# A change to a kernel

A Trainium2 kernel in raw Bass. Each change is traced through the code before it is run; then its result is given, and at the end why.

## The inputs

From the reference program:

~~~python
kernel_name = 'mk_xattn_seq_d2_seqx_r4_ddf4c1'
~~~

The reference program's inputs, by name, type and shape:

~~~text
x: float32 [4, 512, 256]
ctx_768: float32 [4, 1601, 192]
L0_xattn_Wq1: float32 [256, 1024]
L0_xattn_Wk1: float32 [256, 1024]
L0_xattn_Wv1: float32 [256, 1024]
L0_xattn_Wo1: float32 [1024, 256]
L0_xattn_bo1: float32 [256]
L0_xattn_Wq2: float32 [256, 1024]
L0_xattn_Wk2: float32 [192, 1024]
L0_xattn_Wv2: float32 [192, 1024]
L0_xattn_Wo2: float32 [1024, 256]
L0_xattn_bo2: float32 [256]
L0_xattn_Wp: float32 [256, 2048]
L0_xattn_bp: float32 [2048]
L0_xattn_Wf: float32 [1024, 256]
L0_xattn_bf: float32 [256]
L0_xattn_g1: float32 [256]
L0_xattn_b1: float32 [256]
L0_xattn_g2: float32 [256]
L0_xattn_b2: float32 [256]
L0_xattn_g3: float32 [256]
L0_xattn_b3: float32 [256]
L1_xattn_sq_w: float32 [256, 256]
L1_xattn_sk_w: float32 [256, 256]
L1_xattn_sv_w: float32 [256, 256]
L1_xattn_so_w: float32 [256, 256]
L1_xattn_so_b: float32 [256]
L1_xattn_cq_w: float32 [256, 256]
L1_xattn_ck_w: float32 [192, 256]
L1_xattn_cv_w: float32 [192, 256]
L1_xattn_co_w: float32 [256, 256]
L1_xattn_co_b: float32 [256]
L1_xattn_n1_g: float32 [256]
L1_xattn_n1_b: float32 [256]
L1_xattn_n2_g: float32 [256]
L1_xattn_n2_b: float32 [256]
L1_xattn_n3_g: float32 [256]
L1_xattn_n3_b: float32 [256]
L1_xattn_n4_g: float32 [256]
L1_xattn_n4_b: float32 [256]
L1_xattn_f1_w1: float32 [256, 1024]
L1_xattn_f1_b1: float32 [1024]
L1_xattn_f1_w2: float32 [1024, 256]
L1_xattn_f1_b2: float32 [256]
L1_xattn_f2_w1: float32 [256, 1024]
L1_xattn_f2_b1: float32 [1024]
L1_xattn_f2_w2: float32 [1024, 256]
L1_xattn_f2_b2: float32 [256]
~~~

## The kernel

This version passes the check below. Parts that the changes do not touch are left out, as marked.

~~~python
from contextlib import ExitStack
import concourse.bass as bass
from concourse import mybir
F32 = mybir.dt.float32
F32R = mybir.dt.float32r
ALU = mybir.AluOpType
ACT = mybir.ActivationFunctionType
AX = mybir.AxisListType
P = 128
B = 4
NQ = 512
DIM = 256
KT = DIM // P
CTX = 192
CROWS = 2 * P
CREST = CTX - P
SC = 1601
SCP = SC + 1
HEADS = 16
FF = 1024
FT = FF // P
EPS = 1e-5
BANK = 512
class Attention:
    def __init__(self, name, layer, keys, cross):
        self.name, self.layer, self.keys, self.cross = name, layer, keys, cross
# ... lines 27 to 31 left out
        self.NG = B * self.groups_b
# ... lines 33 to 41 left out
    def chunk_rows(self, c):
        return min(P, self.keys - c * P)
    def pair(self, cp):
        return [c for c in (2 * cp, 2 * cp + 1) if c < self.NC]
# ... lines 46 to 49 left out
VECTORS = [("L0_xattn_bo1", 2), ("L0_xattn_bo2", 2), ("L0_xattn_bp", 16), ("L0_xattn_bf", 2),
# ... lines 51 to 59 left out
NVEC = _n
def words(ap):
    return ap.bitcast(F32) if ap.dtype == F32R else ap
class Program:
    def __init__(self, nc, ins, out, keep):
        self.nc, self.ins, self.out, self.keep = nc, ins, out, keep
        self.phase_sems, self.old_sems, self.handles, self.old_handles = ExitStack(), ExitStack(), [], []
        def dram(name, shape, dt):
            return nc.dram_tensor(name, shape, dt, kind="Internal").ap()
# ... lines 69 to 82 left out
    def sbuf(self, name, shape, dt):
        return self.keep.enter_context(self.nc.sbuf_tensor(name, shape, dt))
    def sem(self, name):
        handle = self.phase_sems.enter_context(self.nc.semaphore(name))
        self.handles.append(handle)
        return handle
    def start_phase(self):
        self.old_sems.close()
        self.old_sems, self.old_handles = self.phase_sems, self.handles
        self.phase_sems, self.handles = ExitStack(), []
    def clear_old(self, pool):
        for handle in self.old_handles:
            pool.sem_clear(handle)
    def vcol(self, name, t):
        at = VEC_AT[name] + t
        return self.vec[:, at:at + 1]
def setup_phase(pr):
# ... lines 100 to 102 left out
    with ExitStack() as st:
        block = st.enter_context(nc.Block())
        @block.sync
        def _(sp):
            sp.dma_start(pr.vec[:], pr.ins["vec"]).then_inc(vec_loaded, 16)
            sp.wait_ge(vec_loaded, 16)
        @block.gpsimd
        def _(pool):
            nc.gpsimd.memset(pr.ones[:], 1.0)
            nc.gpsimd.memset(pr.mean_ones[:], 1.0 / DIM)
            nc.gpsimd.memset(pr.ident[:], 0.0).then_inc(const_step, 1)
            nc.gpsimd.memset(pr.den_pick[:], 0.0).then_inc(const_step, 1)
            pool.wait_ge(const_step, 2)
            nc.gpsimd.affine_select(out=pr.ident[:], in_=pr.ident[:], compare_op=ALU.not_equal, fill=1.0,
                                    base=0, pattern=[[-1, P]], channel_multiplier=1).then_inc(const_step, 1)
            nc.gpsimd.affine_select(out=pr.den_pick[:], in_=pr.den_pick[:], compare_op=ALU.not_equal, fill=1.0,
                                    base=-16, pattern=[[-32, 4]], channel_multiplier=1).then_inc(const_step, 1)
            pool.wait_ge(const_step, 4)
def project_phase(pr, name, after=None, ff=None, attn=None, x_in=None, x_out=None):
    nc = pr.nc
# ... lines 123 to 126 left out
    cross = a is not None and a.cross
# ... lines 128 to 131 left out
    NV = a.NC if attn else 0
    AHEAD = {("mean", 0), ("var", 0), ("scale", 0), ("shift", 0), ("after", 0), ("after", 1), ("residual", 0)}
# ... lines 134 to 161 left out
    def d_tiles(kind):
        return {"mean": 1, "var": 1, "q": 1, "k": 1, "out": 1, "gate": int(geglu)}.get(kind, 0)
    def a_tiles(kind):
        return {"gate": 1, "v": vhalf}.get(kind, 0)
    PRE = 2
    ND, NA = sum(d_tiles(k) for k, _ in order), sum(a_tiles(k) for k, _ in order)
    GR = 2 if geglu else 3
    NAB = 2 if after else 4
    NSPLIT = qt * (1 + len(kcols))
    SPL = 4
    VPL = 4 if cross and ff else 2
# ... lines 173 to 175 left out
    def ln_no(ln, b):
        return b * n_ln + ln
    def last_ln():
        return n_ln - 1
    def sem(what):
        return pr.sem(f"{name}_{what}")
# ... lines 182 to 187 left out
    HALVES = [slice(0, NQ // 2), slice(NQ // 2, NQ)]
# ... lines 189 to 195 left out
    with ExitStack() as st:
        def sb(what, shape, dt=F32):
            return st.enter_context(nc.sbuf_tensor(f"{name}_{what}", shape, dt))
        weights = []
        def weight(which, p, t, n):
            pair = [sb(f"{which}_{h}", [p, t, n], F32R) for h in ("hi", "lo")]
            weights.append((which, pair[0], pair[1], p, t, n))
            return pair
# ... lines 204 to 232 left out
        ps = st.enter_context(nc.psum_tensor(f"{name}_ps", [P, 8, BANK], F32))
        pieces, split_by = [], {}
        for which, hi, lo, p, t, n in weights:
# ... lines 236 to 252 left out
        NR = len(rooms)
        def raw_piece(i):
            p, t, n = pieces[i][3:6]
            return rooms[i % NR][0:p, 0:t * n].rearrange("p (t n) -> p t n", t=t)
        block = st.enter_context(nc.Block())
        def product3(out, w, wsl, y, ysl, kts):
            n = 0
            for kt in range(kts):
                for wi, yi in ((0, 0), (0, 1), (1, 0)):
                    last = nc.tensor.matmul(out, w[wi][(slice(None), kt) + wsl], y[yi][(slice(None), kt) + ysl],
                                            start=(n == 0), stop=(n == 3 * kts - 1))
                    n += 1
            return last
        def product5(out, x_, xsl, y, ysl):
            pairs = [(x_[0][:, 0], y[0][:, 0]), (x_[0][:, 0], y[1][:, 0]), (x_[1][:, 0], y[0][:, 0]),
                     (x_[0][:, 1], y[0][:, 1])]
            rest = (x_[0], y[1]) if x_ is not c else (x_[1], y[0])
            pairs.append(tuple(t[:, 1] for t in rest))
            for n, (p_, r_) in enumerate(pairs):
                last = nc.tensor.matmul(out, p_[:, xsl], r_[:, ysl], start=(n == 0), stop=(n == 4))
            return last
        def d_count(b, d):
            return PRE + b * ND + d if b is not None else d
        def k_place(m):
            c0, w = kcols[m % len(kcols)]
            return m // len(kcols), c0, w
        @block.sync
        def _(sp):
            def load_x(b):
                sp.dma_start(x_from[:], x_in[bass.ds(b, 1)].rearrange("b p t n -> (b p) t n")).then_inc(x_loaded, 16)
            def load_o(b):
                for h in range(2):
                    sp.dma_start(words(o[h][:]), pr.o[after[0].name][h][bass.ds(b * ko, ko)]
                                 .rearrange("g p n -> p g n")).then_inc(o_loaded, 16)
            def load_context(b):
                sp.dma_start(ctx_raw[:], pr.ins["ctx"][bass.ds(b, 1)].rearrange("b p t s -> (b p) t s"))\
                    .then_inc(ctx_loaded, 16)
            def rows_of(scr, b, m, c0, w):
                flat = scr.rearrange("(b g) r s -> b (g r) s", b=B)
                return flat[bass.ds(b, 1), m * P:(m + 1) * P, c0:c0 + w].rearrange("b r s -> (b r) s")
            def store_split(b, step, d, scr, m, c0, w):
                n = split_no[step]
                sp.wait_ge(d_read, 1 + d_count(b, d) + 1)
                for part, src in zip(scr, (sp_hi, sp_lo)):
                    sp.dma_start(rows_of(part, b, m, c0, w), words(src[:, n % SPL, 0:w]))\
                        .then_inc(split_stored[n % SPL], 16)
# ... lines 299 to 358 left out
        @block.gpsimd
        def _(pool):
            pr.clear_old(pool)
            if attn and a.layer == 1:
                pad = v_sb[:].rearrange("p s (h m) -> p (s h) m", m=32)
                nc.gpsimd.memset(pad[:, :, 16:32], 0.0).then_inc(pad_done, 1)
                pool.wait_ge(pad_done, 1)
                nc.gpsimd.memset(pad[:, :, 16:17], 1.0).then_inc(pad_done, 1)
        @block.tensor
        def _(pe):
            def element(b, steps):
                nxt = 0 if b is None else b + 1
                d = ac = 0
                def d_bank():
                    if b is not None:
                        pe.wait_ge(d_read, 1 + d_count(b, max(d - 3, 0)))
                    return ps[:, d % 4, :]
                def a_bank():
                    pe.wait_ge(a_read, 1 + b * NA + max(ac - NAB + 1, 0))
                    return ps[:, 4 + ac % NAB, :]
                def statistic(src):
                    out = d_bank()
                    for kt in range(KT):
                        last = nc.tensor.matmul(out, pr.mean_ones[:], src[:, kt, :],
                                                start=(kt == 0), stop=(kt == KT - 1))
                    last.then_inc(d_tile, 1)
                for kind, m in steps:
                    of = nxt if m == 0 else b
# ... lines 387 to 419 left out
                    elif kind in ("q", "k", "v"):
# ... lines 421 to 429 left out
                        elif kind == "k":
                            t, c0, w = k_place(m)
                            rows, cols, out = slice(t * P, (t + 1) * P), slice(c0, c0 + w), d_bank()[:, 0:w]
                            if cross:
                                last = product5(out, wk, rows, c, cols)
                            else:
                                last = product3(out, wk, (rows,), src, (cols,), KT)
                            last.then_inc(d_tile, 1)
                        else:
                            r = a.chunk_rows(m)
                            for hf in range(vhalf):
                                rows, cols = slice(m * P, m * P + r), slice(hf * vw, (hf + 1) * vw)
                                out = a_bank()[0:r, 0:vw]
                                if cross:
                                    last = product5(out, c, rows, wv, cols)
                                else:
                                    last = product3(out, src, (rows,), wv, (cols,), KT)
                                last.then_inc(a_tile, 1)
                                ac += 1
                            ac -= vhalf
# ... lines 450 to 456 left out
        def _(act):
            def element(b, steps):
                nxt = 0 if b is None else b + 1
                d = ac = 0
                def u_round(m):
                    if geglu:
                        act.wait_ge(d_read, 1 + d_count(b, m + 1))
                    else:
                        act.wait_ge(a_read, 1 + b * NA + m + 1)
                    nc.scalar.copy(u[0][:, m, :], uf[:, m % GR, :]).then_inc(u_hi, 1)
                for kind, m in steps:
# ... lines 468 to 476 left out
                    elif kind == "shift":
# ... lines 478 to 480 left out
                        for n, half in enumerate(HALVES):
                            act.wait_ge(scaled, 2 * ln_no(m, of) + n + 1)
                            for kt in range(KT):
                                last = nc.scalar.activation(z[m][0][:, kt, half], ud[:, kt, half], ACT.Identity,
                                                            bias=pr.vcol(ln_vectors[m][1], kt))
                            last.then_inc(z_hi_done, 1)
                    elif kind == "gate":
                        act.wait_ge(a_tile, b * NA + ac + 1)
# ... lines 489 to 532 left out
        def _(dve):
            def element(b, steps):
                nxt = 0 if b is None else b + 1
                d = 0
                def tile_here():
                    dve.wait_ge(d_tile, d_count(b, d) + 1)
                    return ps[:, d % 4, :]
                def u_low(m):
                    dve.wait_ge(u_hi, b * FT + m + 1)
                    nc.vector.tensor_tensor(u[1][:, m, :], uf[:, m % GR, :], u[0][:, m, :].bitcast(F32),
                                            ALU.subtract).then_inc(u_lo, 1)
                for kind, m in steps:
                    of = nxt if m == 0 else b
# ... lines 546 to 554 left out
                    elif kind == "mean":
                        mean = tile_here()
                        for half in HALVES:
                            for kt in range(KT):
                                last = nc.vector.tensor_tensor(xc[:, kt, half], x[:, kt, half], mean[:, half],
                                                               ALU.subtract)
                            last.then_inc(centred, 1)
                        dve.wait_ge(centred, 2 * ln_no(m, of) + 2)
                        dve.sem_inc(d_read, 1)
# ... lines 564 to 568 left out
                    elif kind == "scale":
                        for n, half in enumerate(HALVES):
                            dve.wait_ge(rooted, 2 * ln_no(m, of) + n + 1)
                            for kt in range(KT):
                                last = nc.vector.scalar_tensor_tensor(
                                    out=ud[:, kt, half], in0=xc[:, kt, half],
                                    scalar=pr.vcol(ln_vectors[m][0], kt), in1=dev[:, half],
                                    op0=ALU.mult, op1=ALU.mult)
                            last.then_inc(scaled, 1)
                    elif kind == "shift":
                        for n, half in enumerate(HALVES):
                            dve.wait_ge(z_hi_done, 2 * ln_no(m, of) + n + 1)
                            for kt in range(KT):
                                last = nc.vector.scalar_tensor_tensor(
                                    out=z[m][1][:, kt, half], in0=ud[:, kt, half],
                                    scalar=pr.vcol(ln_vectors[m][1], kt), in1=z[m][0][:, kt, half].bitcast(F32),
                                    op0=ALU.add, op1=ALU.subtract)
                        last.then_inc(z_done, 1)
                    elif kind == "gate":
                        if geglu:
# ... lines 589 to 591 left out
                            nc.vector.scalar_tensor_tensor(
                                out=uf[:, m % GR, :], in0=t, scalar=pr.vcol(ff[4], m), in1=gate[:, m % GR, :],
                                op0=ALU.add, op1=ALU.mult).then_inc(d_read, 1)
                        if m:
                            u_low(m - 1)
                    elif kind == "gate_end":
                        u_low(FT - 1)
                    elif kind == "context":
                        dve.wait_ge(ctx_hi_done, b + 1)
                        nc.vector.tensor_tensor(c[1][:], ctx_raw[:], c[0][:].bitcast(F32),
                                                ALU.subtract).then_inc(ctx_split, 1)
                    elif kind == "out":
                        nc.vector.scalar_tensor_tensor(out=x[:, m, :], in0=tile_here(), scalar=pr.vcol(ff[6], m),
                                                       in1=x[:, m, :], op0=ALU.add, op1=ALU.add)\
                            .then_inc(d_read, 1)
                    elif kind in ("q", "k"):
                        n, w = split_no[kind, m], NQ if kind == "q" else k_place(m)[2]
                        t = tile_here()
                        dve.wait_ge(hi_done, b * NSPLIT + n + 1)
                        nc.vector.tensor_tensor(sp_lo[:, n % SPL, 0:w], t[:, 0:w],
                                                sp_hi[:, n % SPL, 0:w].bitcast(F32), ALU.subtract)\
                            .then_inc(d_read, 1)
                    d += d_tiles(kind)
            dve.sem_inc(d_read, 1)
            dve.sem_inc(u_lo, 1)
            for i in range(len(pieces)):
                dve.wait_ge(w_hi, i + 1)
                hi, lo, stacked = pieces[i][1], pieces[i][2], pieces[i][6]
                if stacked:
                    nc.vector.tensor_tensor(hi[CREST:P], raw_piece(i)[CREST:P], hi[CREST:P].bitcast(F32),
                                            ALU.subtract).then_inc(w_split, 1)
                else:
                    nc.vector.tensor_tensor(lo, raw_piece(i), hi.bitcast(F32), ALU.subtract).then_inc(w_split, 1)
            dve.wait_ge(w_split, len(pieces))
            element(None, prologue)
            with dve.Fori(0, B - 1, 1) as b:
                element(b, order)
            element(B - 1, last_order)
def attend_narrow(pr, name, a):
    nc = pr.nc
    pr.start_phase()
    NC, KP, S, NB, NG = a.NC, a.kp, a.keys, a.NB, a.NG
    SLOTS = 3 if a.cross else 4
    RC = 4
    PAIRS = 2 * 4 * NB
    NI = 2 * PAIRS
    E = 4 * NC
    BANKS = 7
    LEAD = 4 if a.cross else 5
    OS = 3
    T = NG * NC
    HALF = NQ // 2
    LAST = a.chunk_rows(NC - 1)
    NV = 1 + (LAST < P)
    TURN_AT, INVERT_AT = NC + 2, NC + 4 if a.cross else NC + 3
    HIGH_AT = NC + 10 if a.cross else NC + 6
    def pairs_by(tau):
        return min(NG * PAIRS, -(-PAIRS * (NC + LEAD + tau + 1) // NC))
    def cut(tau):
        return (pairs_by(tau - 1) + pairs_by(tau) + 1) // 2
    def unit_of(p):
        return next(tau for tau in range(-1, T) if p < pairs_by(tau))
    def score_place(e):
        tau, j = e // 4, e % 4 // 2
        return e + 2 * (cut(tau) if j else pairs_by(tau - 1))
    unit_at = [unit_of(p) for p in range(NG * PAIRS)]
    def item_place(g):
        tau = unit_at[g // 2]
        return g + (0 if tau < 0 else 4 * tau + (2 if g // 2 < cut(tau) else 4))
    users = {score_place(e): (0, e) for e in range(4 * T)}
    users.update({item_place(g): (1, g) for g in range(2 * NG * PAIRS)})
    def by_turns(i):
        return not a.cross or i == NG - 1
    def sem(what):
        return pr.sem(f"{name}_{what}")
    loaded = [sem(f"loaded{s}") for s in range(SLOTS)]
    v_loaded = [sem(f"v_loaded{s}") for s in range(SLOTS)]
    fill_set, minus_set, filled, pad_set = sem("fill_set"), sem("minus_set"), sem("filled"), sem("pad_set")
    item_done, item_read, max_done, turned = sem("item_done"), sem("item_read"), sem("max_done"), sem("turned")
    max_stored, row_loaded = ([sem(f"{what}{n}") for n in range(2)] for what in ("max_stored", "row_loaded"))
    st_done, exp_done, pv_done, pv_copied = sem("st_done"), sem("exp_done"), sem("pv_done"), sem("pv_copied")
    den_loaded, inv_loaded = ([sem(f"{what}{s}") for s in range(OS)] for what in ("den_loaded", "inv_loaded"))
    inverted, inv_stored, divided = sem("inverted"), sem("inv_stored"), sem("divided")
    sums_turned, inv_turned = sem("sums_turned"), sem("inv_turned")
    o_hi_done, o_lo_done = sem("o_hi_done"), sem("o_lo_done")
    o_stored = [sem(f"o_stored{s}") for s in range(OS)]
    with ExitStack() as st:
        def sb(what, shape, dt=F32):
            return st.enter_context(nc.sbuf_tensor(f"{name}_{what}", shape, dt))
        kst = [sb(f"k_stack{s}", [P, 2, KP], F32R) for s in range(SLOTS)]
        qst = [sb(f"q_stack{s}", [P, 2, NQ], F32R) for s in range(SLOTS)]
        v = [sb(f"v{s}", [P, NC, P]) for s in range(SLOTS)]
        prob = sb("prob", [P, RC, 4, BANK])
        blk_max = sb("blk_max", [P, 2, 16, NB]) if NB > 1 else None
        row_max = sb("row_max", [P, 2, 32])
        row_turned = sb("row_turned", [P, 2, 32])
        o_full = sb("o_full", [P, OS, NQ])
        den, inv = sb("den", [P, OS, 16]), sb("inv", [P, OS, NQ])
        sums = sb("sums", [P, NQ])
        o_hi, o_lo = sb("o_hi", [P, OS, NQ], F32R), sb("o_lo", [P, OS, NQ], F32R)
        ring = st.enter_context(nc.psum_tensor(f"{name}_ring", [P, BANKS, BANK], F32))
        pv = st.enter_context(nc.psum_tensor(f"{name}_pv", [P, BANK], F32))
        block = st.enter_context(nc.Block())
        fill = prob[0:32].rearrange("p c h n -> p (c h n)")[:, 0:2 * KP].rearrange("p (j s) -> p j s", j=2)
        def item_of(g):
            i, m = divmod(g, NI)
            j, m = divmod(m, NI // 2)
            t, m = divmod(m, 2 * NB)
            return i, j, t, m // 2, m % 2
        @block.sync
        def _(sp):
            def load_kq(n):
                s = n % SLOTS
                if n >= SLOTS:
                    sp.wait_ge(st_done, (n - SLOTS + 1) * E)
                k_hi, k_lo = (t[n].rearrange("(j x) s -> x j s", j=2) for t in pr.k[a.name])
                q_hi, q_lo = (t[n].rearrange("(j x) s -> x j s", j=2) for t in pr.q[a.name])
                for part, (k_, q_) in enumerate(((k_hi, q_hi), (k_lo, q_hi), (k_hi, q_lo))):
                    sp.dma_start(words(kst[s][part:P:4]), k_).then_inc(loaded[s], 16)
                    sp.dma_start(words(qst[s][part:P:4]), q_).then_inc(loaded[s], 16)
            def load_v(n):
                s, vs, full = n % SLOTS, pr.v[a.name][n], NC - (LAST < P)
                if n >= SLOTS:
                    sp.wait_ge(pv_done, 2 * (n - SLOTS + 1) * NC)
                sp.dma_start(v[s][:, 0:full, :], vs[:, 0:full, :]).then_inc(v_loaded[s], 16)
                if full < NC:
                    sp.dma_start(v[s][0:LAST, full:NC, :], vs[0:LAST, full:NC, :]).then_inc(v_loaded[s], 16)
            def store_maxima(n):
                sp.wait_ge(turned, n + 1)
                if n >= 2:
                    sp.wait_ge(row_loaded[n % 2], 16 * (n // 2))
                sp.dma_start(pr.maxima[n % 2].rearrange("c (b i) -> b c i", b=4), row_turned[:, n % 2, :])\
                    .then_inc(max_stored[n % 2], 16)
            def load_maxima(n):
                sp.wait_ge(max_stored[n % 2], 16 * (n // 2 + 1))
                sp.dma_start(words(qst[n % SLOTS][63:P:64]),
                             pr.maxima[n % 2][0:16].rearrange("(r j t) i -> r j (t i)", r=2, j=2))\
                    .then_inc(row_loaded[n % 2], 16)
            def load_sums(n):
                if by_turns(n):
                    return
                sp.wait_ge(pv_copied, n + 1)
                sp.dma_start(den[:, n % OS, :], o_full[16:P:32, n % OS, :].rearrange("h (x i) -> h x i", x=32))\
                    .then_inc(den_loaded[n % OS], 16)
            def store_inverses(n):
                if by_turns(n):
                    return
                sp.wait_ge(inverted, n + 1)
                if n >= 2:
                    sp.wait_ge(inv_loaded[(n - 2) % OS], 16 * ((n - 2) // OS + 1))
                sp.dma_start(pr.inverse[n % 2][0:16].rearrange("c (y i) -> (c y) i", i=16), den[:, n % OS, :])\
                    .then_inc(inv_stored, 16)
            def load_inverses(n):
                if by_turns(n):
                    return
                sp.wait_ge(inv_stored, 16 * (n + 1))
                if n >= OS:
                    sp.wait_ge(divided, n - OS + 1)
                rows = pr.inverse[n % 2][0:16].rearrange("(h u c) i -> h u (c i)", h=4, u=1)
                sp.dma_start(inv[:, n % OS, :], rows.to_broadcast([4, 32, NQ])).then_inc(inv_loaded[n % OS], 16)
            def store(n):
                sp.wait_ge(o_lo_done, n + 1)
                for dst, src in zip(pr.o[a.name], (o_hi, o_lo)):
                    sp.dma_start(dst[n], words(src[:, n % OS, :])).then_inc(o_stored[n % OS], 16)
            def at(step, n):
                if 0 <= n < NG:
                    step(n)
            for n in range(SLOTS - 1):
                load_kq(n)
                load_v(n)
            store_maxima(0)
            load_maxima(0)
            if not a.cross:
                store_maxima(1)
            for i in range(NG + 3):
                if a.cross:
                    at(load_kq, i + SLOTS - 1)
                    at(load_sums, i - 1)
                    at(load_v, i + SLOTS - 1)
                    at(store_inverses, i - 1)
                    at(load_inverses, i - 1)
                    at(store_maxima, i + 1)
                    at(load_maxima, i + 1)
                    at(store, i - 1)
                else:
                    at(load_maxima, i + 1)
                    at(load_kq, i + SLOTS - 1)
                    at(load_v, i + SLOTS - 1)
                    at(store_maxima, i + 2)
                    at(store, i - 3)
            for s in range(OS):
                sp.wait_ge(o_stored[s], 32 * len(range(s, NG, OS)))
        @block.gpsimd
        def _(pool):
            pr.clear_old(pool)
            nc.gpsimd.memset(fill, 0.0).then_inc(fill_set, 1)
            pool.wait_ge(fill_set, 1)
            nc.gpsimd.memset(fill[0:2], -1.0).then_inc(minus_set, 1)
            nc.gpsimd.memset(row_max[:], 0.0).then_inc(pad_set, 1)
            def divide(i):
                pool.wait_ge(pv_copied, i + 1)
                if by_turns(i):
                    pool.wait_ge(inv_turned, 1 if a.cross else i + 1)
                else:
                    pool.wait_ge(inv_loaded[i % OS], 16 * (i // OS + 1))
                nc.gpsimd.tensor_tensor(o_full[:, i % OS, :], o_full[:, i % OS, :], inv[:, i % OS, :], ALU.mult)\
                    .then_inc(divided, 1)
            def low_part(i):
                pool.wait_ge(o_hi_done, i + 1)
                nc.gpsimd.tensor_tensor(o_lo[:, i % OS, :], o_full[:, i % OS, :],
                                        o_hi[:, i % OS, :].bitcast(F32), ALU.subtract).then_inc(o_lo_done, 1)
            for i in range(NG):
                divide(i)
                low_part(i)
        @block.tensor
        def _(pe):
            def bank_free(n):
                if n >= BANKS:
                    of_maxima, m = users[n - BANKS]
                    pe.wait_ge(item_read if of_maxima else exp_done, m + 1)
            def maxima(p0, p1):
                for g in range(2 * p0, 2 * p1):
                    i, j, t, nb, r = item_of(g)
                    if g % NI == 0:
                        pe.wait_ge(loaded[i % SLOTS], 16 * 6 * (i // SLOTS + 1))
                    if g == 0:
                        pe.wait_ge(filled, 16 * 5 * SLOTS)
                    n = item_place(g)
                    bank_free(n)
                    rows, at = slice(64 * r, 64 * r + 63), a.block_at[nb]
                    nc.tensor.matmul(ring[:, n % BANKS, 0:a.blk], qst[i % SLOTS][rows, j, t * P:(t + 1) * P],
                                     kst[i % SLOTS][rows, j, at:at + a.blk], start=True, stop=True)\
                        .then_inc(item_done, 1)
            def scores(i, ch, j):
                if ch == 0 and j == 0:
                    pe.wait_ge(row_loaded[i % 2], 16 * (i // 2 + 1))
                keys = a.chunk_rows(ch)
                for r in range(2):
                    e = i * E + 4 * ch + 2 * j + r
                    n = score_place(e)
                    bank_free(n)
                    rows = slice(64 * r, 64 * r + 64)
                    nc.tensor.matmul(ring[0:keys, n % BANKS, :], kst[i % SLOTS][rows, j, ch * P:ch * P + keys],
                                     qst[i % SLOTS][rows, j, :], start=True, stop=True).then_inc(st_done, 1)
            def values(tau, half):
                i, ch = divmod(tau, NC)
                keys, cols = a.chunk_rows(ch), slice(half * HALF, (half + 1) * HALF)
                if ch == 0:
                    cols = slice(0, NQ)
                    if half == 1:
                        return
                if ch == 0 and half == 0:
                    pe.wait_ge(v_loaded[i % SLOTS], 16 * NV * (i // SLOTS + 1))
                    if i:
                        pe.wait_ge(pv_copied, i)
                if half == 0:
                    pe.wait_ge(exp_done, 4 * (tau + 1))
                for h in range(4):
                    last = nc.tensor.matmul(pv[32 * h:32 * h + 32, cols], v[i % SLOTS][0:keys, ch, 32 * h:32 * h + 32],
                                            prob[0:keys, tau % RC, h, cols],
                                            start=(ch == 0), stop=(ch == NC - 1 and half == 1))
                last.then_inc(pv_done, 2 if ch == 0 else 1)
            maxima(0, pairs_by(-1))
            for tau in range(T):
                i, ch = divmod(tau, NC)
                scores(i, ch, 0)
                maxima(pairs_by(tau - 1), cut(tau))
                if tau and a.cross:
                    values(tau - 1, 0)
                scores(i, ch, 1)
                if tau and not a.cross:
                    values(tau - 1, 0)
                maxima(cut(tau), pairs_by(tau))
                if tau:
                    values(tau - 1, 1)
            values(T - 1, 0)
            values(T - 1, 1)
        @block.scalar
        def _(act):
            def fill_rows():
                act.wait_ge(minus_set, 1)
                for s in range(SLOTS):
                    act.dma_start(words(kst[s][63:P:64]), fill[0:2]).then_inc(filled, 16)
                    for r in range(2):
                        zero = fill[2:17]
                        act.dma_start(words(kst[s][64 * r + 3:64 * r + 60:4]), zero).then_inc(filled, 16)
                        act.dma_start(words(qst[s][64 * r + 3:64 * r + 60:4]), zero[:, :, 0:NQ]).then_inc(filled, 16)
                act.wait_ge(filled, 16 * 5 * SLOTS)
            def raw_copy(i):
                act.wait_ge(pv_done, 2 * (i + 1) * NC)
                if i >= OS:
                    act.wait_ge(o_lo_done, i - OS + 1)
                nc.scalar.copy(o_full[:, i % OS, :], pv[:]).then_inc(pv_copied, 1)
            def high_part(i):
                act.wait_ge(divided, i + 1)
                if i >= OS:
                    act.wait_ge(o_stored[i % OS], 32 * (i // OS))
                nc.scalar.copy(o_hi[:, i % OS, :], o_full[:, i % OS, :]).then_inc(o_hi_done, 1)
            fill_rows()
            for tau in range(T):
                i, ch = divmod(tau, NC)
                if ch == 1 and i:
                    raw_copy(i - 1)
                if tau >= HIGH_AT and (tau - HIGH_AT) % NC == 0:
                    high_part((tau - HIGH_AT) // NC)
                if tau >= RC:
                    act.wait_ge(pv_done, 2 * (tau - RC + 1))
                keys = a.chunk_rows(ch)
                for m in range(4):
                    e = 4 * tau + m
                    act.wait_ge(st_done, e + 1)
                    nc.scalar.activation(prob[0:keys, tau % RC, m, :], ring[0:keys, score_place(e) % BANKS, :],
                                         ACT.Exp, scale=a.scale).then_inc(exp_done, 1)
            raw_copy(NG - 1)
            for i in range((T - 1 - HIGH_AT) // NC + 1, NG):
                high_part(i)
        @block.vector
        def _(dve):
            def turn(i):
                dve.wait_ge(item_read, (i + 1) * NI)
                if NB > 1:
                    nc.vector.reduce_max(row_max[:, i % 2, 0:16], blk_max[:, i % 2], AX.X).then_inc(max_done, 1)
                    dve.wait_ge(max_done, i + 1)
                if i >= 2:
                    dve.wait_ge(max_stored[i % 2], 16 * (i // 2))
                nc.vector.transpose(row_turned[:, i % 2, :], row_max[:, i % 2, :]).then_inc(turned, 1)
            def turn_sums(i):
                dve.wait_ge(pv_copied, i + 1)
                nc.vector.transpose(sums[:], o_full[:, i % OS, :]).then_inc(sums_turned, 1)
            def invert_turned(i):
                n = 1 if a.cross else i + 1
                dve.wait_ge(sums_turned, n)
                if a.cross:
                    dve.wait_ge(inv_stored, 16 * (NG - 1))
                nc.vector.reciprocal(den[:, i % OS, :], sums[:].rearrange("p (k i) -> p k i", i=32)[:, :, 16])\
                    .then_inc(inverted, 1)
                dve.wait_ge(inverted, i + 1)
                if i >= OS:
                    dve.wait_ge(divided, i - OS + 1)
                cols = den[:, i % OS, :].rearrange("p (k o) -> p k o", o=1)
                nc.vector.transpose(inv[:, i % OS, :], cols.to_broadcast([P, 16, 32])).then_inc(inv_turned, 1)
            def invert(i):
                dve.wait_ge(den_loaded[i % OS], 16 * (i // OS + 1))
                nc.vector.reciprocal(den[:, i % OS, :], den[:, i % OS, :]).then_inc(inverted, 1)
            def blocks(g0, g1):
                for g in range(g0, g1):
                    i, j, t, nb, r = item_of(g)
                    c = 8 * r + 4 * j + t
                    dst = blk_max[:, i % 2, c, nb:nb + 1] if NB > 1 else row_max[:, i % 2, c:c + 1]
                    dve.wait_ge(item_done, g + 1)
                    nc.vector.reduce_max(dst, ring[:, item_place(g) % BANKS, 0:a.blk], AX.X).then_inc(item_read, 1)
                    if g % NI == NI - 1:
                        turn(i)
            dve.wait_ge(pad_set, 1)
            blocks(0, 2 * pairs_by(-1))
            for tau in range(T):
                if a.cross and tau >= INVERT_AT and (tau - INVERT_AT) % NC == 0:
                    invert((tau - INVERT_AT) // NC)
                blocks(2 * pairs_by(tau - 1), 2 * pairs_by(tau))
                if not a.cross and tau >= TURN_AT and (tau - TURN_AT) % NC == 0:
                    turn_sums((tau - TURN_AT) // NC)
                if not a.cross and tau >= INVERT_AT and (tau - INVERT_AT) % NC == 0:
                    invert_turned((tau - INVERT_AT) // NC)
            for i in range((T - 1 - INVERT_AT) // NC + 1, NG - 1):
                invert(i)
            turn_sums(NG - 1)
            invert_turned(NG - 1)
def attend_wide(pr, name, a):
    nc = pr.nc
    pr.start_phase()
    NC, NCP, KP, S, NB, NG = a.NC, a.NCP, a.kp, a.keys, a.NB, a.NG
    SLOTS = 3 if a.cross else 5
    RC = 3 if a.cross else 4
    OS = 3 if a.cross else 4
    PAIRS = 4 * NB
    NI = 2 * PAIRS
    E = 2 * NC
    BANKS = 6
    LEAD = 3
    T = NG * NCP
    LAST = a.chunk_rows(NC - 1)
    NV = 1 + (LAST < P)
    DEN_AT = NCP + 2
    HIGH_AT = DEN_AT + (3 if a.cross else 1)
    SUM_AT, MERGE_AT = 2 * NCP + 1, 2 * NCP + 3
    TURN_AT, INVERT_AT, DIVIDE_AT, LOW_AT = (2 * DEN_AT + n for n in ((1, 3, 5, 7) if a.cross else (0, 1, 1, 3)))
    pool_sums = [(cp, h) for cp in range(1, min(NCP, 6)) for h in range(2)]
    dve_sums = [(cp, h) for cp in range(6, NCP) for h in range(2)]
    def pairs_by(w):
        return min(NG * PAIRS, -(-PAIRS * (NCP + min(LEAD, w + 1) + w + 1) // NCP))
    def cut(w):
        return max(pairs_by(w - 1), pairs_by(w) - 2) if a.cross else pairs_by(w)
    def bank_order():
        blocks = [(True, g) for g in range(2 * pairs_by(-1))]
        for w in range(T):
            i, cp = divmod(w, NCP)
            blocks += [(False, step_of(i, cp, ch % 2, h)) for ch in a.pair(cp) for h in range(2)]
            blocks += [(True, g) for g in range(2 * pairs_by(w - 1), 2 * pairs_by(w))]
        return blocks
    def step_of(i, cp, k, h):
        return i * E + 4 * cp + 2 * k + h
    users = bank_order()
    place = {block: n for n, block in enumerate(users)}
    def score_bank(e):
        return place[False, e] % BANKS
    def max_bank(g):
        return place[True, g] % BANKS
    def sem(what):
        return pr.sem(f"{name}_{what}")
    loaded = [sem(f"loaded{s}") for s in range(SLOTS)]
    loaded2 = [sem(f"loaded_second{s}") for s in range(SLOTS)]
    v_loaded = [sem(f"v_loaded{s}") for s in range(SLOTS)]
    minus_set, pad_set = sem("minus_set"), sem("pad_set")
    item_done, item_read, max_done, turned = sem("item_done"), sem("item_read"), sem("max_done"), sem("turned")
    max_stored, row_loaded = ([sem(f"{what}{n}") for n in range(2)] for what in ("max_stored", "row_loaded"))
    st_done, exp_done, pv_done, pv_copied = sem("st_done"), sem("exp_done"), sem("pv_done"), sem("pv_copied")
    pool_sum, dve_sum, merged, den_done = sem("pool_sum"), sem("dve_sum"), sem("merged"), sem("den_done")
    sums_turned, inverted, inv_turned = sem("sums_turned"), sem("inverted"), sem("inv_turned")
    divided, o_hi_done, o_lo_done = sem("divided"), sem("o_hi_done"), sem("o_lo_done")
    o_stored = [sem(f"o_stored{s}") for s in range(OS)]
    with ExitStack() as st:
        def sb(what, shape, dt=F32):
            return st.enter_context(nc.sbuf_tensor(f"{name}_{what}", shape, dt))
        kst = [sb(f"k_stack{s}", [P, 2, KP], F32R) for s in range(SLOTS)]
        qst = [sb(f"q_stack{s}", [P, 2, NQ], F32R) for s in range(SLOTS)]
        k2 = [sb(f"k_second{s}", [65, 2, KP], F32R) for s in range(SLOTS)]
        q2 = [sb(f"q_second{s}", [65, 2, NQ], F32R) for s in range(SLOTS)]
        v = [sb(f"v{s}", [P, NC, P]) for s in range(SLOTS)]
        prob = sb("prob", [P, RC, 2, 2, BANK])
        prob_sum = sb("prob_sum", [P, 2, 2, BANK])
        CS = 1 if a.cross else 2
        chunk_sum = sb("chunk_sum", [P, CS, 2, NQ])
        blk_max = sb("blk_max", [P, 2, 8, NB]) if NB > 1 else None
        row_max, row_turned = sb("row_max", [P, 2, 32]), sb("row_turned", [P, 2, 32])
        den, inv_cols = sb("den", [P, NQ]), sb("inv_cols", [P, 16])
        o_raw = sb("o_raw", [P, 2, NQ])
        o_hi, o_lo = sb("o_hi", [P, OS, NQ], F32R), sb("o_lo", [P, OS, NQ], F32R)
        ring = st.enter_context(nc.psum_tensor(f"{name}_ring", [P, BANKS, BANK], F32))
        sums = st.enter_context(nc.psum_tensor(f"{name}_sums", [P, BANK], F32))
        pv = st.enter_context(nc.psum_tensor(f"{name}_pv", [P, BANK], F32))
        block = st.enter_context(nc.Block())
        def pair_of(p):
            i, m = divmod(p, PAIRS)
            return i, m // NB, m % NB
        def prob_of(w, h):
            return prob[:, w % RC, h]
        @block.sync
        def _(sp):
            def load_kq(n):
                s = n % SLOTS
                if n >= SLOTS:
                    sp.wait_ge(st_done, (n - SLOTS + 1) * E)
                (k_hi, k_lo), q_hi = (t[n] for t in pr.k[a.name]), pr.q[a.name][0][n]
                for h in range(2):
                    for half, part in enumerate((k_hi, k_lo) if h == 0 else (k_lo, k_hi)):
                        sp.dma_start(words(kst[s][64 * half:64 * half + 64, h]), part[64 * h:64 * h + 64])\
                            .then_inc(loaded[s], 16)
                for half in range(2):
                    sp.dma_start(words(qst[s][64 * half:64 * half + 64]), q_hi.rearrange("(h r) s -> r h s", h=2))\
                        .then_inc(loaded[s], 16)
            def load_second(n):
                s, k_hi, q_lo = n % SLOTS, pr.k[a.name][0][n], pr.q[a.name][1][n]
                for dst, src in ((k2[s], k_hi), (q2[s], q_lo)):
                    sp.dma_start(words(dst[0:64]), src.rearrange("(h r) s -> r h s", h=2)).then_inc(loaded2[s], 16)
            def load_v(n):
                s, vs, full = n % SLOTS, pr.v[a.name][n], NC - (LAST < P)
                if n >= SLOTS:
                    sp.wait_ge(pv_done, (n - SLOTS + 1) * NC)
                sp.dma_start(v[s][:, 0:full, :], vs[:, 0:full, :]).then_inc(v_loaded[s], 16)
                if full < NC:
                    sp.dma_start(v[s][0:LAST, full:NC, :], vs[0:LAST, full:NC, :]).then_inc(v_loaded[s], 16)
            def store_maxima(n):
                sp.wait_ge(turned, n + 1)
                if n >= 2:
                    sp.wait_ge(row_loaded[n % 2], 16 * (n // 2))
                sp.dma_start(pr.maxima[n % 2].rearrange("c (b i) -> b c i", b=4), row_turned[:, n % 2, :])\
                    .then_inc(max_stored[n % 2], 16)
            def load_maxima(n):
                sp.wait_ge(max_stored[n % 2], 16 * (n // 2 + 1))
                sp.dma_start(words(q2[n % SLOTS][64:65]), pr.maxima[n % 2][0:8].rearrange("(o h t) i -> o h (t i)", o=1, h=2))\
                    .then_inc(row_loaded[n % 2], 16)
            def store(n):
                sp.wait_ge(o_lo_done, n + 1)
                for dst, src in zip(pr.o[a.name], (o_hi, o_lo)):
                    sp.dma_start(dst[n], words(src[:, n % OS, :])).then_inc(o_stored[n % OS], 16)
            def at(step, n):
                if 0 <= n < NG:
                    step(n)
# ... lines 1080 to 1108 left out
        @block.gpsimd
        def _(pool):
            pr.clear_old(pool)
            nc.gpsimd.memset(row_max[:], 0.0).then_inc(pad_set, 1)
            pool.wait_ge(pad_set, 1)
            for s in range(SLOTS):
                nc.gpsimd.memset(k2[s][64:65].bitcast(F32), -1.0).then_inc(minus_set, 1)
                pool.wait_ge(minus_set, s + 1)
            def add(i, m):
                cp, h = pool_sums[m]
                pool.wait_ge(exp_done, step_of(i, cp, 1, h) + 1)
                if cp == 1:
                    if i:
                        pool.wait_ge(merged, 2 * i if dve_sums else (i - 1) * 2 + h + 1)
                    other = prob_of(i * NCP, h)
                else:
                    pool.wait_ge(pool_sum, i * len(pool_sums) + m - 1)
                    other = prob_sum[:, h]
                nc.gpsimd.tensor_tensor(prob_sum[:, h], prob_of(i * NCP + cp, h), other, ALU.add)\
                    .then_inc(pool_sum, 1)
            def merge(i, h):
                pool.wait_ge(pool_sum, i * 2 + h + 1)
                if i >= CS:
                    pool.wait_ge(den_done, i - CS + 1)
                nc.gpsimd.tensor_tensor(chunk_sum[:, i % CS, h, :], prob_sum[:, h, 0, :], prob_sum[:, h, 1, :], ALU.add)\
                    .then_inc(merged, 1)
# ... lines 1135 to 1140 left out
        def _(pe):
            def bank_free(block):
                n = place[block]
                if n >= BANKS:
                    of_maxima, m = users[n - BANKS]
                    pe.wait_ge(item_read if of_maxima else exp_done, m + 1)
            def maxima(p0, p1):
                for p in range(p0, p1):
                    i, t, nb = pair_of(p)
                    if p % PAIRS == 0:
                        pe.wait_ge(loaded[i % SLOTS], 16 * 6 * (i // SLOTS + 1))
                    for h in range(2):
                        g = 2 * p + h
                        bank_free((True, g))
                        rows, at = slice(64 * h, 64 * h + 64), a.block_at[nb]
                        nc.tensor.matmul(ring[:, max_bank(g), 0:a.blk], qst[i % SLOTS][rows, h, t * P:(t + 1) * P],
                                         kst[i % SLOTS][rows, h, at:at + a.blk], start=True, stop=True)\
                            .then_inc(item_done, 1)
# ... lines 1159 to 1172 left out
            def denominators(i):
                pe.wait_ge(merged, 2 * (i + 1))
                if i:
                    pe.wait_ge(o_lo_done, i)
                for h in range(2):
                    last = nc.tensor.matmul(sums[64 * h:64 * h + 64, :], pr.ones[:, 0:64],
                                            chunk_sum[:, i % CS, h, :], start=True, stop=True)
                last.then_inc(den_done, 1)
            def values(w):
                i, cp = divmod(w, NCP)
                for ch in a.pair(cp):
# ... lines 1184 to 1189 left out
                    for h in range(2):
                        last = nc.tensor.matmul(pv[64 * h:64 * h + 64, :], v[i % SLOTS][0:keys, ch, 64 * h:64 * h + 64],
                                                prob_of(w, h)[0:keys, ch % 2, :], start=(ch == 0), stop=(ch == NC - 1))
                    last.then_inc(pv_done, 1)
            def sums_at(w):
                if w >= DEN_AT and (w - DEN_AT) % NCP == 0 and (w - DEN_AT) // NCP < NG:
                    denominators((w - DEN_AT) // NCP)
# ... lines 1197 to 1210 left out
        def _(act):
            def raw_copy(i):
                act.wait_ge(pv_done, (i + 1) * NC)
                if i >= 2:
                    act.wait_ge(divided, i - 1)
                nc.scalar.copy(o_raw[:, i % 2, :], pv[:]).then_inc(pv_copied, 1)
            def high_part(i):
                act.wait_ge(divided, i + 1)
                if i >= OS:
                    act.wait_ge(o_stored[i % OS], 32 * (i // OS))
                nc.scalar.copy(o_hi[:, i % OS, :], sums[:]).then_inc(o_hi_done, 1)
            def prob_free(w, h):
                i, cp = divmod(w, NCP)
                act.wait_ge(pv_done, i * NC + min(NC, 2 * cp + 2))
                one = (max(cp, 1), h)
                if one in pool_sums:
                    act.wait_ge(pool_sum, i * len(pool_sums) + pool_sums.index(one) + 1)
                else:
                    act.wait_ge(dve_sum, i + 1)
# ... lines 1230 to 1248 left out
        def _(dve):
            def turn(i):
                dve.wait_ge(item_read, 2 * (i + 1) * PAIRS)
                if NB > 1:
                    nc.vector.reduce_max(row_max[:, i % 2, 0:8], blk_max[:, i % 2], AX.X).then_inc(max_done, 1)
                    dve.wait_ge(max_done, i + 1)
                if i >= 2:
                    dve.wait_ge(max_stored[i % 2], 16 * (i // 2))
                nc.vector.transpose(row_turned[:, i % 2, :], row_max[:, i % 2, :]).then_inc(turned, 1)
            def blocks(p0, p1):
                for p in range(p0, p1):
                    i, t, nb = pair_of(p)
                    for h in range(2):
                        g, c = 2 * p + h, 4 * h + t
                        dst = blk_max[:, i % 2, c, nb:nb + 1] if NB > 1 else row_max[:, i % 2, c:c + 1]
                        dve.wait_ge(item_done, g + 1)
                        nc.vector.reduce_max(dst, ring[:, max_bank(g), 0:a.blk], AX.X).then_inc(item_read, 1)
                    if p % PAIRS == PAIRS - 1:
                        turn(i)
            def turn_sums(i):
                dve.wait_ge(den_done, i + 1)
                nc.vector.transpose(den[:], sums[:]).then_inc(sums_turned, 1)
            def invert(i):
                dve.wait_ge(sums_turned, i + 1)
                nc.vector.reciprocal(inv_cols[:], den[:].rearrange("p (k i) -> p k i", i=32)[:, :, 0])\
                    .then_inc(inverted, 1)
                dve.wait_ge(inverted, i + 1)
                nc.vector.transpose(sums[:], inv_cols[:].rearrange("p (k o) -> p k o", o=1).to_broadcast([P, 16, 32]))\
                    .then_inc(inv_turned, 1)
            def last_sum(i):
                cp = NCP - 1
                rows = a.chunk_rows(2 * cp)
                dve.wait_ge(exp_done, step_of(i, cp, 0, 1) + 1)
                dve.wait_ge(pool_sum, (i + 1) * len(pool_sums))
                nc.vector.tensor_tensor(prob_sum[0:rows, :, 0, :], prob_sum[0:rows, :, 0, :],
                                        prob[0:rows, (i * NCP + cp) % RC, :, 0, :], ALU.add).then_inc(dve_sum, 1)
            def last_merge(i):
                if i >= CS:
                    dve.wait_ge(den_done, i - CS + 1)
                dve.wait_ge(dve_sum, i + 1)
                nc.vector.tensor_tensor(chunk_sum[:, i % CS], prob_sum[:, :, 0, :], prob_sum[:, :, 1, :], ALU.add)\
                    .then_inc(merged, 2)
            def divide(i):
                dve.wait_ge(pv_copied, i + 1)
                dve.wait_ge(inv_turned, i + 1)
                nc.vector.tensor_tensor(sums[:], o_raw[:, i % 2, :], sums[:], ALU.mult).then_inc(divided, 1)
            def low_part(i):
                dve.wait_ge(o_hi_done, i + 1)
                if i >= OS:
                    dve.wait_ge(o_stored[i % OS], 32 * (i // OS))
                nc.vector.tensor_tensor(o_lo[:, i % OS, :], sums[:], o_hi[:, i % OS, :].bitcast(F32), ALU.subtract)\
                    .then_inc(o_lo_done, 1)
            def late(step, half, at):
                if half >= at and (half - at) % (2 * NCP) == 0 and (half - at) // (2 * NCP) < NG:
                    step((half - at) // (2 * NCP))
# ... lines 1304 to 1339 left out
_WEIGHTS = (["L0_xattn_" + w for w in ("Wq1", "Wk1", "Wv1", "Wo1", "Wq2", "Wk2", "Wv2", "Wo2", "Wp", "Wf")]
            + ["L1_xattn_" + w for w in ("sq_w", "sk_w", "sv_w", "so_w", "cq_w", "ck_w", "cv_w", "co_w",
                                         "f1_w1", "f1_w2", "f2_w1", "f2_w2")])
def kernel(**inputs):
# ... lines 1344 to 1348 left out
    def feature_major(t, p):
        return _np.ascontiguousarray(t.reshape(B, t.shape[1], -1, p).transpose(0, 3, 2, 1))
# ... lines 1351 to 1367 left out
    ins = {n: nc.dram_tensor(n + "_in", t.shape, _mybir.dt.from_np(t.dtype), kind="ExternalInput").ap()
           for n, t in arrays.items()}
    out = nc.dram_tensor("out_x", (B, P, KT, NQ), F32, kind="ExternalOutput").ap()
# ... lines 1371 to 1375 left out
~~~

## The check

Each version is built for the chip and then run in the instruction-level simulator with its race detector on. The run must end, and the outputs must be finite and agree with the reference within bounds. A version can fail by a data race, a semaphore race, a deadlock, NaN or inf, wrong values, a read of memory that it has not written, or a refusal by the build. The simulator fills memory that was never written with NaN and refuses most reads of bytes that still belong to an earlier tile.

## Change 1, to the kernel above

~~~diff
--- before.py
+++ after.py
@@ -791,7 +791,7 @@
             def divide(i):
                 pool.wait_ge(pv_copied, i + 1)
                 if by_turns(i):
-                    pool.wait_ge(inv_turned, 1 if a.cross else i + 1)
+                    pool.wait_ge(inv_turned, i + 1)
                 else:
                     pool.wait_ge(inv_loaded[i % OS], 16 * (i // OS + 1))
                 nc.gpsimd.tensor_tensor(o_full[:, i % OS, :], o_full[:, i % OS, :], inv[:, i % OS, :], ALU.mult)\
@@ -800,7 +800,7 @@
                 pool.wait_ge(o_hi_done, i + 1)
                 nc.gpsimd.tensor_tensor(o_lo[:, i % OS, :], o_full[:, i % OS, :],
                                         o_hi[:, i % OS, :].bitcast(F32), ALU.subtract).then_inc(o_lo_done, 1)
-            for i in range(NG):
+            for i in range(NG - 1):
                 divide(i)
                 low_part(i)
         @block.tensor
@@ -956,6 +956,13 @@
                 invert(i)
             turn_sums(NG - 1)
             invert_turned(NG - 1)
+            last = (NG - 1) % OS
+            dve.wait_ge(inv_turned, 1 if a.cross else NG)
+            nc.vector.tensor_tensor(o_full[:, last, :], o_full[:, last, :], inv[:, last, :], ALU.mult)\
+                .then_inc(divided, 1)
+            dve.wait_ge(o_hi_done, NG)
+            nc.vector.tensor_tensor(o_lo[:, last, :], o_full[:, last, :], o_hi[:, last, :].bitcast(F32), ALU.subtract)\
+                .then_inc(o_lo_done, 1)
 def attend_wide(pr, name, a):
     nc = pr.nc
     pr.start_phase()
~~~

### Trace

1. Hunks in order.
 - Hunk 1: pool `divide(i)` now waits for `inv_turned` at `i + 1` in every by-turns case.
 - Hunk 2: the pool loop becomes `range(NG - 1)`, so the pool no longer runs `divide(NG - 1)` and `low_part(NG - 1)`.
 - Hunk 3: after `invert_turned(NG - 1)` the vector queue multiplies `o_full[:, last]` by `inv[:, last]` and increments `divided`. It then waits for `o_hi_done` at NG, writes `o_lo[:, last]` and increments `o_lo_done`.

2. Sizes. The narrow phase works on four heads of 32 padded columns per group, so 16 heads give 4 groups per batch and NG = 16. The lines computing `groups_b` are partly left out, but `HEADS = 16` and `for h in range(4)` fit this. OS = 3, so `last` = 15 % 3 = 0. Self attention has 512 keys, so NC = 4 and T = 64. Cross attention has 1601 keys, so NC = 13 and T = 208.

3. Can hunk 1 hang the cross case, where `inv_turned` reaches only 1? There `by_turns(i)` is `i == NG - 1` = 15, and the pool loop ends at 14, so that branch is never taken. In the self case `i + 1` is the old value. The question closes on the new loop bound.

4. Operands of the new multiply. `turn_sums(15)` waits `pv_copied` at 16, so `o_full` slot 0 holds group 15 before the multiply on the same queue. `inv` slot 0 comes from the transpose that increments `inv_turned`. The wait is 1 in cross and 16 in self, each the exact total. Both inputs are SBUF tensors starting at partition 0, which is legal for the vector engine.

5. Is slot 0 of `o_lo` free? `o_hi_done` at 16 follows `high_part(15)`, which waits `o_stored[0]` at 32 * 5. Groups 0, 3, 6, 9 and 12 are five stores of two DMAs, so slot 0 is free.

6. `divided` now has two incrementing engines. Who can satisfy `act.wait_ge(divided, i + 1)` in `high_part(14)`, value 15? In cross, HIGH_AT = 23, so `high_part(14)` falls at tau = 23 + 14 * 13 = 205, inside the loop. `raw_copy(15)` comes later on the scalar queue and raises `pv_copied` to 16, without which the vector multiply cannot begin. Cross therefore orders the two increments through that wait.

7. Self has HIGH_AT = 10, and (63 - 10) // 4 = 13, so the loop ends with `high_part(13)` at tau 62. After it come `raw_copy(15)`, then `high_part(14)` and `high_part(15)`. The order of step 6 is therefore absent here. `raw_copy(15)` waits `pv_done` and `o_lo_done` at 13 only.

8. Does the vector queue itself wait for pool `divide(14)`? INVERT_AT = 7, so `invert_turned(14)` runs at tau 63 and raises `inv_turned` to 15, which frees `divide(14)` once the pool has finished `low_part(13)`. The vector queue goes on to `turn_sums(15)`, and `invert_turned(15)` waits `divided` at only 15 - 3 + 1 = 13. The new lines add only `inv_turned` at 16, a semaphore of its own queue. Nothing orders the vector increment after the pool's fifteenth. With `divided` at 14 from groups 0 to 13, either increment can make it 15.

9. The consequence is that `high_part(14)` may start on the vector engine's increment and read `o_full` slot 2 while the pool is still multiplying it. The Trainium skill's overview states that engines run in parallel and are ordered only by semaphores, so separate queue positions do not help. Before the change all sixteen increments came from one pool stream.

10. `o_lo_done` has the same shape. `store(14)` waits for 15. Pool `low_part(14)` is released by `o_hi_done` at 15, the vector subtraction by 16. `high_part(15)` waits `divided` at 16, which proves `divide(14)` but not `low_part(14)`. The vector increment can therefore meet `store(14)`'s wait, in cross as well as self.

11. Hang check: every total still reaches 16, and the vector wait on `o_hi_done` needs only scalar `high_part(15)`, which needs `divided` at 16 from increments already issued. No cycle appears.

12. Weighing. The ambiguous waits are structural: `divided` at 15 in self and `o_lo_done` at 15 in both. Actual timing may let the pool go first, leaving values right, but the detector should still see a wait that different unordered increments can meet. The overlap on `o_full` or `o_lo` is its consequence and ranks second. The forecast is a semaphore race.

Verdict before the run: it fails with a semaphore race (chance of passing: 6 in 100).

### Result

The version failed with a semaphore race.

~~~text
SemaphoreRace: DVE (I-28015) increments semaphore 151:a2_divided from 15 to 16 and is not ordered after Activation (I-27339)'s wait for it >= 15, which can be met by Pool (I-25060) (incremented it to 15) and also by this update: on hardware the wait may pass after either.
~~~

## Trying a fix

Step 8 found this: DVE's a2_divided increment, 15 to 16 here, is unordered after Pool's fifteenth, so either can meet Activation's wait for 15. DVE must wait for NG - 1 before its multiply. Step 10's `o_lo_done` slip needs the same wait before the subtraction.

~~~diff
--- before.py
+++ after.py
@@ -959,7 +959,9 @@
             last = (NG - 1) % OS
             dve.wait_ge(inv_turned, 1 if a.cross else NG)
+            dve.wait_ge(divided, NG - 1)
             nc.vector.tensor_tensor(o_full[:, last, :], o_full[:, last, :], inv[:, last, :], ALU.mult)\
                 .then_inc(divided, 1)
             dve.wait_ge(o_hi_done, NG)
+            dve.wait_ge(o_lo_done, NG - 1)
             nc.vector.tensor_tensor(o_lo[:, last, :], o_full[:, last, :], o_hi[:, last, :].bitcast(F32), ALU.subtract)\
                 .then_inc(o_lo_done, 1)
~~~

Each vector increment now follows all fifteen pool increments that the earlier waits count, so neither can stand in for one of them. The new risk is a cycle, but `divide(14)` needs only earlier work, and `low_part(14)` needs `high_part(14)`, which does not depend on the vector multiply once `divided` is 15. Totals stay 16 and no memory is added. A fault hidden elsewhere in the handover remains the smaller risk. Chance of passing: 93 in 100.

The patched version passed the check.

The run confirms that the patched version passes; it was not run on a chip. The patch cures the fault and keeps the last group on the vector engine, but the multiply can no longer overlap Pool's `divide(14)`, nor the subtraction Pool's `low_part(14)`. "DVE must wait" is too strong: separate semaphores for the last group would also do. The `o_lo_done` wait mends the second place by argument from the code, as no run tested it alone.

## Why change 1 failed

An increment that a wait for at least a count did not count is safe when it is ordered after the wait, or after the increments that the wait counted. In self, DVE's increment of `divided` is ordered neither after Activation's wait for 15 nor after Pool's fifteenth increment, which is what the message reports. Before the change Pool made all the increments of `divided` and of `o_lo_done` in its own sequence, so the last could not stand in for an earlier one.

On a chip. On hardware the values could come out wrong (not run). If DVE increments first, `high_part(14)` can copy `o_full` slot 2 before Pool has divided it. The overview page says engines run in parallel, ordered only by semaphores.

The trace in hindsight. Steps 7 and 8 decided it, by finding that self lacks the order that step 6 finds in cross.

Step 11 is loose: "from increments already issued". Step 8 itself shows that in self Pool's fifteenth may still be pending when the vector queue reaches its multiply. No cycle follows there, because `divide(14)` needs `inv_turned` at 15, which `invert_turned(14)` has already supplied, and nothing from the new vector multiply. In cross it needs `inv_loaded` instead, which rests on `invert(14)`, also ahead of the multiply on the vector queue. That is also why the added wait on `divided` cannot deadlock the patched version.

Step 10's second fault, `store(14)` waiting for `o_lo_done` at 15, holds in the code, but the failing run stopped at `divided` and did not report it. The patched version orders the vector increment after Pool's `low_part(14)`.

To carry over. When the last trip of a loop moves to another engine but keeps incrementing the same counting semaphore, check for each wait on an earlier count whether the moved increment is ordered after that wait or after the increments it counted; a correct final total does not show it.
